# A change to a kernel

A Trainium2 kernel in Tile for eight cores. Each change is traced through the code before it is run; then its result is given, and at the end why.

## The reference

~~~python
import numpy as np
import jax
import jax.numpy as jnp
def _softmax(x, axis=-1):
    return jax.nn.softmax(x, axis=axis)
def _gelu(x):
    return jax.nn.gelu(x, approximate=True)
def _silu(x):
    return jax.nn.silu(x)
def _sigmoid(x):
    return jax.nn.sigmoid(x)
def _layernorm(x, axis=-1, eps=1e-05):
    m = jnp.mean(x, axis=axis, keepdims=True)
    v = jnp.var(x, axis=axis, keepdims=True)
    return (x - m) / jnp.sqrt(v + eps)
def _scatter_add(tgt, idx, src, axis=0):
    return tgt.at[idx].add(src)
def _segment_sum(src, seg, n):
    return jax.ops.segment_sum(src, seg, n)
kernel_name = 'mk_seq_preln_d1_jaxref_r8_f338ad'
def setup_float32(seed: int=0):
    np.random.seed(seed)
    _w = jnp.asarray
    def _L0_attn_setup():
        import jax, jax.numpy as jnp
        import numpy as np
        B, S, E, H, D = (4, 256, 128, 16, 64)
        def _large_negative_number(dtype):
            return jnp.asarray(-0.7 * jnp.finfo(dtype).max, dtype=dtype)
        key = jax.random.key(0)
        k1, k2, k3 = jax.random.split(key, 3)
        x = jax.random.normal(k1, (B, S, E), dtype=jnp.float32)
        qkv_w = jax.random.normal(k2, (E, H, 3 * D), dtype=jnp.float32) * (1.0 / np.sqrt(E))
        qkv_b = jnp.zeros((H, 3 * D), dtype=jnp.float32)
        out_w = jax.random.normal(k3, (H, D, E), dtype=jnp.float32) * (1.0 / np.sqrt(H * D))
        out_b = jnp.zeros((E,), dtype=jnp.float32)
        return {'x': x, 'qkv_w': qkv_w, 'qkv_b': qkv_b, 'out_w': out_w, 'out_b': out_b}
    _L0_attn_in = _L0_attn_setup()
    def _L0_ffn_setup():
        import jax, jax.numpy as jnp
        import numpy as np
        TOP_K = 2
        def _ffn(x, gw, uw, dw):
            return jax.nn.silu(x @ gw.T) * (x @ uw.T) @ dw.T
        key = jax.random.key(0)
        ks = jax.random.split(key, 8)
        w = lambda k, shape: jax.random.normal(k, shape, jnp.float32) * 0.02
        return dict(x=jax.random.normal(ks[0], (4, 256, 128), jnp.float32), gate_w=w(ks[1], (8, 128)), expert_gate=w(ks[2], (8, 352, 128)), expert_up=w(ks[3], (8, 352, 128)), expert_down=w(ks[4], (8, 128, 352)), shared_gate=w(ks[5], (352, 128)), shared_up=w(ks[6], (352, 128)), shared_down=w(ks[7], (128, 352)))
    _L0_ffn_in = _L0_ffn_setup()
    _d = {'L0_attn_x': _L0_attn_in['x'], 'L0_attn_qkv_w': _L0_attn_in['qkv_w'], 'L0_attn_qkv_b': _L0_attn_in['qkv_b'], 'L0_attn_out_w': _L0_attn_in['out_w'], 'L0_attn_out_b': _L0_attn_in['out_b'], 'L0_ffn_gate_w': _L0_ffn_in['gate_w'], 'L0_ffn_expert_gate': _L0_ffn_in['expert_gate'], 'L0_ffn_expert_up': _L0_ffn_in['expert_up'], 'L0_ffn_expert_down': _L0_ffn_in['expert_down'], 'L0_ffn_shared_gate': _L0_ffn_in['shared_gate'], 'L0_ffn_shared_up': _L0_ffn_in['shared_up'], 'L0_ffn_shared_down': _L0_ffn_in['shared_down']}
    _x0 = _d['L0_attn_x']
    _d['L0_attn_x'] = jax.random.normal(jax.random.fold_in(jax.random.key(0), 1), (1, 2048, 128), dtype=_x0.dtype)
    del _x0
    return _d
def reference_float32(L0_attn_x, L0_attn_qkv_w, L0_attn_qkv_b, L0_attn_out_w, L0_attn_out_b, L0_ffn_gate_w, L0_ffn_expert_gate, L0_ffn_expert_up, L0_ffn_expert_down, L0_ffn_shared_gate, L0_ffn_shared_up, L0_ffn_shared_down):
    def _L0_attn_ref(x, qkv_w, qkv_b, out_w, out_b):
        import jax, jax.numpy as jnp
        import numpy as np
        B, S, E, H, D = (4, 256, 128, 16, 64)
        def _large_negative_number(dtype):
            return jnp.asarray(-0.7 * jnp.finfo(dtype).max, dtype=dtype)
        qkv = jnp.einsum('bse,ehd->bshd', x, qkv_w) + qkv_b
        q, k, v = jnp.split(qkv, 3, axis=-1)
        logits = jnp.einsum('bqhd,bkhd->bhqk', q, k)
        logits = logits / jnp.sqrt(jnp.asarray(q.shape[-1], logits.dtype))
        mask = jnp.tril(jnp.ones((q.shape[1], q.shape[1]), dtype=jnp.bool_))
        logits = jnp.where(mask, logits, _large_negative_number(logits.dtype))
        probs = jax.nn.softmax(logits, axis=-1)
        attn = jnp.einsum('bhqk,bkhd->bqhd', probs, v)
        return jnp.einsum('bqhd,hde->bqe', attn, out_w) + out_b
    def _L0_ffn_ref(x, gate_w, expert_gate, expert_up, expert_down, shared_gate, shared_up, shared_down):
        import jax, jax.numpy as jnp
        import numpy as np
        TOP_K = 2
        def _ffn(x, gw, uw, dw):
            return jax.nn.silu(x @ gw.T) * (x @ uw.T) @ dw.T
        B, S, H = x.shape
        xf = x.reshape(-1, H)
        T = xf.shape[0]
        E = expert_gate.shape[0]
        shared = _ffn(xf, shared_gate, shared_up, shared_down)
        logits = xf @ gate_w.T
        probs = jax.nn.softmax(logits, axis=-1)
        topw, topi = jax.lax.top_k(probs, TOP_K)
        topw = topw / (topw.sum(-1, keepdims=True) + 1e-20)
        comb = jnp.zeros((T, E), xf.dtype).at[jnp.arange(T)[:, None], topi].add(topw)
        def body(acc, ws):
            gw, uw, dw, wcol = ws
            return (acc + _ffn(xf, gw, uw, dw) * wcol[:, None], None)
        routed, _ = jax.lax.scan(body, jnp.zeros_like(xf), (expert_gate, expert_up, expert_down, comb.T))
        return (shared + routed).reshape(B, S, H)
    x = L0_attn_x
    x = x + _L0_attn_ref(_layernorm(x, axis=-1), L0_attn_qkv_w, L0_attn_qkv_b, L0_attn_out_w, L0_attn_out_b)
    x = x + _L0_ffn_ref(_layernorm(x, axis=-1), L0_ffn_gate_w, L0_ffn_expert_gate, L0_ffn_expert_up, L0_ffn_expert_down, L0_ffn_shared_gate, L0_ffn_shared_up, L0_ffn_shared_down)
    return x
_drawn_inputs = setup_float32
def setup_float32(seed=0):
    import zlib
    import numpy as np
    out = dict(_drawn_inputs(seed))
    spreads = {'L0_attn_qkv_b': (0.0, 0.1), 'L0_attn_out_b': (0.0, 0.1)}
    factors = {'L0_ffn_gate_w': 8.0,
     'L0_ffn_expert_gate': 8.0,
     'L0_ffn_expert_up': 8.0,
     'L0_ffn_expert_down': 8.0,
     'L0_ffn_shared_gate': 5.962,
     'L0_ffn_shared_up': 5.923,
     'L0_ffn_shared_down': 5.963}
    for name, (base, spread) in spreads.items():
        noise = np.random.default_rng([zlib.crc32(name.encode()), seed]).standard_normal(out[name].shape)
        drawn = base * np.exp(spread * noise) if base else spread * noise
        out[name] = jnp.asarray(drawn.astype(out[name].dtype))
    for name, factor in factors.items():
        out[name] = (out[name] * factor).astype(out[name].dtype)
    return out
def setup_inputs():
    return {k: jnp.asarray(v).astype(jnp.bfloat16) for k, v in setup_float32(0).items()}
def reference(**inputs):
    out = reference_float32(**{k: v.astype(jnp.float32) for k, v in inputs.items()})
    return jax.tree.map(lambda v: v.astype(jnp.bfloat16), out)
~~~

## The kernel

This version passes the check below.

~~~python
from contextlib import ExitStack
from concourse import mybir
import concourse.bass as bass
BF = mybir.dt.bfloat16
HF = mybir.dt.float16
F32 = mybir.dt.float32
U32 = mybir.dt.uint32
ACT = mybir.ActivationFunctionType
ALU = mybir.AluOpType
ET = mybir.EngineType
W8 = ("core_a", "core_b", "hbm")
GRP = [list(range(8))]
def input_shard_spec():
    return {
        "L0_attn_qkv_w": (None, W8, None),
        "L0_attn_qkv_b": (W8, None),
        "L0_ffn_expert_gate": (W8, None, None),
        "L0_ffn_expert_up": (W8, None, None),
        "L0_ffn_expert_down": (W8, None, None),
    }
def kernel(tc, ins, outs):
    nc = tc.nc
    st = ExitStack()
    x = ins["L0_attn_x"]
    out = outs[0]
    V, A, PE, GP, SP = nc.vector, nc.scalar, nc.tensor, nc.gpsimd, nc.sync
    C_ = st.enter_context(tc.sbuf_pool(name="const", bufs=1))
    Wk = st.enter_context(tc.sbuf_pool(name="work", bufs=2))
    psM = st.enter_context(tc.psum_pool(name="psM", bufs=2))
    psS = st.enter_context(tc.psum_pool(name="psS", bufs=2))
    xnT = C_.tile([128, 2048], HF, name="xnT0")
    xnTc = [None] + [C_.tile([128, 8, 64], HF, name=f"xnT{c}") for c in (1, 2, 3)]
    recvA = C_.tile([128, 8, 128], HF, name="recvA")
    recv2 = C_.tile([128, 8, 64], HF, name="recv2")
    recv3 = C_.tile([128, 8, 64], HF, name="recv3")
    wall = C_.tile([128, 8, 1152], BF, name="wall")
    finA = C_.tile([128, 8, 128], BF, name="finA")
    fin2 = C_.tile([64, 8, 128], BF, name="fin2")
    fin3 = C_.tile([64, 8, 128], BF, name="fin3")
    sched = tc.manual_schedule(engines={ET.PE, ET.Activation, ET.DVE, ET.Pool, ET.SP})
    sched.__enter__()
    A.preload_act_table_set("natural_log_exp_and_others")
    x0 = C_.tile([128, 4, 128], BF, name="x0")
    xsrc = x[0, 0:512, :].rearrange("(t p) e -> p t e", p=128)
    wqkv = C_.tile([128, 3, 2, 64], BF, name="wqkv")
    bqn = C_.tile([3, 2, 64], BF, name="bqn")
    xo1 = C_.tile([64, 1, 128], BF, name="xo1")
    xo23 = C_.tile([128, 1, 128], BF, name="xo23")
    pidA = A.partition_id()
    own = lambda c, p: x[0, bass.ds(p * 64 + 512 * c, 64), :]
    A.dma_start(out=xo1[:, 0, :], in_=own(1, pidA))
    for i in range(2):
        SP.dma_start(out=x0[:, 2 * i:2 * i + 2, :], in_=xsrc[:, 2 * i:2 * i + 2, :])
    for h in range(2):
        SP.dma_start(out=wqkv[:, :, h, :], in_=ins["L0_attn_qkv_w"][:, h, :].rearrange("e (k d) -> e k d", k=3))
    SP.dma_start(out=bqn[:], in_=ins["L0_attn_qkv_b"][:, :].rearrange("h (k d) -> k h d", k=3))
    pidS = SP.partition_id()
    SP.dma_start(out=xo23[0:64, 0, :], in_=own(2, pidS))
    SP.dma_start(out=xo23[64:128, 0, :], in_=own(3, pidS))
    nat = {}
    for nm, pre in (("e", "L0_ffn_expert_"), ("s", "L0_ffn_shared_")):
        for k, w in enumerate(("gate", "up")):
            src = ins[pre + w]
            src = src[0, :, :] if nm == "e" else src[:, :]
            t = C_.tile([88, 4, 128], BF, name=f"nat_{nm}{w}")
            SP.dma_start(out=t[:], in_=src.rearrange("(b p) e -> p b e", p=88))
            nat[nm, k] = t
        src = ins[pre + "down"]
        src = src[0, :, :] if nm == "e" else src[:, :]
        t = C_.tile([128, 352], BF, name=f"nat_{nm}down")
        SP.dma_start(out=t[:], in_=src)
        nat[nm, 2] = t
    wo = C_.tile([128, 8, 128], BF, name="wo")
    SP.dma_start(out=wo[:], in_=ins["L0_attn_out_w"][:, :, :].rearrange("(r h) d e -> (h d) r e", h=2))
    gwn = C_.tile([8, 128], BF, name="gwn")
    SP.dma_start(out=gwn[:], in_=ins["L0_ffn_gate_w"][:, :])
    obb = C_.tile([128, 128], BF, name="obb")
    SP.dma_start(out=obb[:], in_=ins["L0_attn_out_b"][:].unsqueeze(0).to_broadcast([128, 128]))
    xo = C_.tile([128, 3, 128], BF, name="xo")
    for c in range(4):
        dst = xo[64 * c:64 * c + 64, 0, :] if c < 2 else xo[0:64, c - 1, :]
        SP.dma_start(out=dst, in_=own(c, pidS))
    warm = C_.tile([128, 512], BF, name="warm")
    V.memset(warm[:], 0.0)
    idh = C_.tile([128, 128], HF, name="idh")
    idb = C_.tile([128, 128], BF, name="idb")
    eps = C_.tile([128, 1], F32, name="eps")
    V.memset(eps[:], 1e-5)
    idf = C_.tile([128, 128], F32, name="idf")
    GP.memset(idf[:], 0.0)
    GP.affine_select(out=idf[:], in_=idf[:], pattern=[[-1, 128]], compare_op=ALU.not_equal, fill=1.0, base=0,
                     channel_multiplier=1)
    GP.tensor_copy(out=idh[:], in_=idf[:])
    GP.tensor_copy(out=idb[:], in_=idf[:])
    VA = C_.tile([128, 16, 2, 65], HF, name="VA")
    GP.memset(VA[:, :, :, 64:65], 1.0)
    mhalf = C_.tile([128, 2], F32, name="mhalf")
    GP.memset(mhalf[:], -0.5)
    wsh = C_.tile([128, 1152], BF, name="wsh")
    wmine = C_.tile([128, 1152], BF, name="wmine")
    GP.memset(wmine[:], 0.0)
    GP.memset(wsh[:], 0.0)
    iot = C_.tile([128, 8], F32, name="iot")
    GP.iota(iot[:], pattern=[[1, 8]], base=0, channel_multiplier=0, allow_small_or_imprecise_dtypes=True)
    cvec = C_.tile([128, 8], F32, name="cvec")
    GP.memset(cvec[:], 1e-20)
    GP.memset(cvec[:, 0:2], 1.0)
    cstack = ExitStack()
    cc = cstack.enter_context(tc.collective(
        replica_groups=GRP,
        shared_outs=[t[:] for t in (*xnTc[1:], recvA, recv2, recv3, wall, finA, fin2, fin3)], sems=11))
    sems = list(cc.sems)
    nsem = [0]
    def bcast(dst, src, **kw):
        k = nsem[0]
        nsem[0] += 1
        n = cc.remote_dma_broadcast_einops(dst, src, remote_sem=sems[k], **kw)
        cc.wait_inc(sems[k], n, acquire=[dst])
    wps = psM.tile([128, 512], F32, name="wps", tag="acc1", bufs=1)
    def warmup(n, w=128):
        for i in range(n):
            PE.matmul(wps[:, 0:w], lhsT=warm[:, 0:128], rhs=warm[:, 0:w], start=True, stop=True)
    def stats(src, mv, i, n=128):
        sts = Wk.tile([128, 6], F32, name="sts", bufs=4)
        V.bn_stats(out=sts[0:n, :], in_=src)
        V.bn_aggr(out=mv[0:n, i, :], in_=sts[0:n, :])
    def rstd_act(mv, rs, nt, n=128):
        lnv = Wk.tile([128, 4], F32, name="lnv", bufs=4)
        A.activation(out=lnv[0:n, 0:nt], in_=mv[0:n, 0:nt, 1], func=ACT.Ln, bias=eps[0:n, :])
        A.activation(out=rs[0:n, 0:nt], in_=lnv[0:n, 0:nt], func=ACT.Exp, scale=-0.5)
    def norm(eng, dst, src, mv, rs, i, n=128):
        eng.tensor_scalar(out=dst, in0=src, scalar1=mv[0:n, i, 0:1], scalar2=rs[0:n, i:i + 1], op0=ALU.subtract,
                          op1=ALU.mult)
    QT = C_.tile([128, 2048], HF, name="QT")
    KT = C_.tile([128, 2048], HF, name="KT")
    bq = C_.tile([128, 3], F32, name="bq")
    wq = [wqkv[:, k, :, :].rearrange("p h d -> p (h d)") for k in range(3)]
    def proj_k(cols, src):
        n = cols.stop - cols.start
        pk = psM.tile([128, 512], F32, name="pk", tag="misc")
        PE.matmul(pk[:, 0:n], lhsT=wq[1], rhs=src, start=True, stop=True)
        V.tensor_scalar_add(out=KT[:, cols], in0=pk[:, 0:n], scalar1=bq[:, 1:2])
    def proj_q(cols, src, act=False):
        n = cols.stop - cols.start
        pq = psM.tile([128, 512], F32, name="pq", tag="misc")
        PE.matmul(pq[:, 0:n], lhsT=wq[0], rhs=src, start=True, stop=True)
        if act:
            A.activation(out=QT[:, cols], in_=pq[:, 0:n], func=ACT.Identity, bias=bq[:, 0:1])
        else:
            V.tensor_scalar_add(out=QT[:, cols], in0=pq[:, 0:n], scalar1=bq[:, 0:1])
    def proj_v(t0, srcs):
        n = len(srcs)
        pv = psM.tile([128, 4, 2, 64], F32, name="pv", tag="misc")
        for i, s in enumerate(srcs):
            PE.matmul(pv[:, i, :, :], lhsT=s, rhs=wq[2], start=True, stop=True)
        V.tensor_copy(out=VA[:, t0:t0 + n, :, 0:64], in_=pv[:, 0:n])
    mv0 = C_.tile([128, 4, 2], F32, name="mv0")
    rs0 = C_.tile([128, 4], F32, name="rs0")
    mvo = C_.tile([128, 2, 2], F32, name="mvo")
    V.memset(mvo[:], 1.0)
    rso = C_.tile([128, 2], F32, name="rso")
    xn0 = C_.tile([128, 4, 128], HF, name="xn0")
    warmup(9, 512)
    for t in range(2):
        stats(x0[:, t, :], mv0, t)
    rstd_act(mv0[:, 0:2, :], rs0[:, 0:2], 2)
    for t in range(2, 4):
        stats(x0[:, t, :], mv0, t)
    rstd_act(mv0[:, 2:4, :], rs0[:, 2:4], 2)
    xno = C_.tile([128, 2, 128], HF, name="xno")
    xto = C_.tile([128, 2, 128], HF, name="xto")
    tps = []
    for i in range(2):
        for t in (2 * i, 2 * i + 1):
            norm(V, xn0[:, t, :], x0[:, t, :], mv0, rs0, t)
        if i == 0:
            stats(xo1[:, 0, :], mvo, 0, 64)
            rstd_act(mvo[:, 0:1, :], rso[:, 0:1], 1, 64)
        tp = psM.tile([128, 2, 128], HF, name="tp", tag="misc")
        for t in range(2):
            PE.transpose(tp[:, t, :], xn0[:, 2 * i + t, :], idh[:])
        warmup(3)
        tps.append(tp)
    norm(V, xno[0:64, 0, :], xo1[:, 0, :], mvo, rso, 0, 64)
    tpb = psM.tile([128, 3], BF, name="tpb", tag="acc0", bufs=1)
    PE.transpose(tpb[:], bqn[:].rearrange("p h d -> p (h d)"), idb[0:3, 0:3])
    V.tensor_copy(out=bq[:], in_=tpb[:])
    for i in range(2):
        A.copy(out=xnT[:, 256 * i:256 * i + 256], in_=tps[i][:].rearrange("p a b -> p (a b)"))
    def own_T(i):
        n = 64 if i == 0 else 128
        tp = psM.tile([128, 128], HF, name="tpo", tag="misc")
        PE.transpose(tp[:, 0:n], xno[0:n, i, :], idh[0:n, 0:n])
        V.tensor_copy(out=xto[:, i, 0:n], in_=tp[:, 0:n])
        for j, c in enumerate((1,) if i == 0 else (2, 3)):
            bcast(xnTc[c][:], xto[:, i, 64 * j:64 * j + 64], repeat="R p f -> S p R f")
    for i in range(2):
        t = psS.tile([128, 2, 512], F32, name="kq", tag="s")
        cols = slice(256 * i, 256 * i + 256)
        PE.matmul(t[:, 0, 0:256], lhsT=wq[1], rhs=xnT[:, cols], start=True, stop=True)
        PE.matmul(t[:, 1, 0:256], lhsT=wq[0], rhs=xnT[:, cols], start=True, stop=True)
        warmup(2)
        if i == 0:
            V.tensor_scalar_add(out=KT[:, cols], in0=t[:, 0, 0:256], scalar1=bq[:, 1:2])
            A.activation(out=QT[:, cols], in_=t[:, 1, 0:256], func=ACT.Identity, bias=bq[:, 0:1])
            own_T(0)
        else:
            V.tensor_scalar_add(out=QT[:, cols], in0=t[:, 1, 0:256], scalar1=bq[:, 0:1])
            V.tensor_scalar_add(out=KT[:, cols], in0=t[:, 0, 0:256], scalar1=bq[:, 1:2])
    warmup(6)
    def own23():
        stats(xo23[:, 0, :], mvo, 1)
        ve = C_.tile([128, 1], F32, name="veo")
        V.tensor_scalar_add(out=ve[:], in0=mvo[:, 1, 1:2], scalar1=1e-5)
        GP.tensor_tensor(out=rso[:, 1:2], in0=ve[:], in1=mhalf[:, 0:1], op=ALU.pow)
    def own23n():
        norm(V, xno[:, 1, :], xo23[:, 0, :], mvo, rso, 1)
    def xchunk(c):
        s = xnTc[c][:].rearrange("p r j -> p (r j)")
        return s
    def tri(c, half):
        k, qo = 4 * c + 2 * half, 256 * half
        segs = []
        for h in range(2):
            o = 128 + 384 * h
            segs += [(h, k, qo, 256, o), (h, k + 1, qo + 128, 128, o + 256)]
        return dict(c=c, segs=segs, lo=128, hi=896, mask=True)
    groups = []
    for c in range(4):
        gl = [tri(c, 0),
              dict(c=c, segs=[(h, 4 * c + i, 256, 256, 512 * h + 256 * i) for h in range(2) for i in range(2)], lo=0,
                   hi=1024, mask=False),
              tri(c, 1)]
        for kb in range(4 * c):
            gl.append(dict(c=c, segs=[(h, kb, 0, 512, 512 * h) for h in range(2)], lo=0, hi=1024, mask=False))
        gl[-1]["last"] = True
        groups += gl
    accs = [[None, None] for _ in range(4)]
    Pp = st.enter_context(tc.sbuf_pool(name="P", bufs=4))
    def emit_S(g):
        s = psS.tile([128, 1024], F32, name="s", tag="s")
        n = len(g["segs"]) // 2
        for i in range(n):
            for h in range(2):
                (hh, kb, qo, w, o) = g["segs"][h * n + i]
                PE.matmul(s[:, o:o + w], lhsT=KT[64 * h:64 * h + 64, 128 * kb:128 * kb + 128],
                          rhs=QT[64 * h:64 * h + 64, 512 * g["c"] + qo:512 * g["c"] + qo + w], start=True, stop=True)
        p = Pp.tile([128, 1024], BF, name="p")
        lo, hi = g["lo"], g["hi"]
        A.activation(out=p[:, lo:hi], in_=s[:, lo:hi], func=ACT.Exp, scale=0.125)
        if g["mask"]:
            for o in (128, 384):
                ap = p[:, 128:896].rearrange("p (h q) -> p h q", h=2)[:, :, o - 128:o]
                GP.affine_select(out=ap, in_=ap, pattern=[[0, 2], [1, 128]], compare_op=ALU.is_ge, fill=0.0, base=0,
                                 channel_multiplier=-1)
        g["p"] = p
    def emit_PV(g):
        c = g["c"]
        for (h, kb, qo, w, o) in g["segs"]:
            for i in range(w // 128):
                t = qo // 128 + i
                b = t // 2
                first = accs[c][b] is None
                if first:
                    accs[c][b] = psM.tile([128, 2, 2, 65], F32, name=f"acc{b}", tag=f"acc{b}", bufs=1)
                PE.matmul(accs[c][b][:, t % 2, h, :], lhsT=g["p"][:, o + 128 * i:o + 128 * i + 128],
                          rhs=VA[:, kb, h, :], start=first, stop=g.get("last", False), skip_group_check=True)
    Ons = {}
    def finish1(c):
        On = Wk.tile([128, 4, 128], HF, name="On")
        rc = Wk.tile([128, 2, 4], F32, name="rc")
        for i in range(2):
            a = accs[c][i]
            V.reciprocal(out=rc[:, i, :], in_=a[:, :, :, 64].rearrange("p a b -> p (a b)"))
            V.tensor_tensor(out=On[:, 2 * i:2 * i + 2, :].rearrange("p t (h d) -> p (t h) d", h=2),
                            in0=a[:, :, :, 0:64].rearrange("p t h d -> p (t h) d"),
                            in1=rc[:, i, :].unsqueeze(2).to_broadcast([128, 4, 64]), op=ALU.mult)
        Ons[c] = On
    def finish2(c):
        tp = psM.tile([128, 4, 128], HF, name="otp", tag="misc")
        for t in range(4):
            PE.transpose(tp[:, t, :], Ons[c][:, t, :], idh[:])
        snd = Wk.tile([128, 8, 64], HF, name="snd")
        V.tensor_scalar_add(out=snd[:].rearrange("p a b -> p (a b)"), in0=tp[:].rearrange("p a b -> p (a b)"),
                            scalar1=bq[:, 2:3])
        dst = (recvA[:, :, 0:64], recvA[:, :, 64:128], recv2[:], recv3[:])[c]
        bcast(dst, snd[:], rearrange="R p S f -> S p R f")
    gwT = C_.tile([128, 8], F32, name="gwT")
    def gate_w():
        ps = psM.tile([128, 8], BF, name="gtp", tag="misc")
        PE.transpose(ps[:], gwn[:], idb[0:8, 0:8])
        V.tensor_copy(out=gwT[:], in_=ps[:])
    def weights(nm, dst):
        ps = psM.tile([128, 2, 4, 88], BF, name="wtp", tag="misc")
        for k in range(2):
            for b in range(4):
                PE.transpose(ps[:, k, b, :], nat[nm, k][:, b, :], idb[0:88, 0:88])
        V.tensor_copy(out=dst[:, 0:768].rearrange("p (k f) -> p k f", k=2)[:, :, 0:352],
                      in_=ps[:].rearrange("p k b f -> p k (b f)"))
        ps2 = psM.tile([128, 3, 128], BF, name="wtp2", tag="misc")
        for b in range(3):
            n = 128 if b < 2 else 96
            PE.transpose(ps2[0:n, b, :], nat[nm, 2][:, 128 * b:128 * b + n], idb[:])
        V.tensor_copy(out=dst[:, 768:1024], in_=ps2[:, 0:2, :].rearrange("p a b -> p (a b)"))
        V.tensor_copy(out=dst[0:96, 1024:1152], in_=ps2[0:96, 2, :])
    xr = C_.tile([128, 3, 128], F32, name="xr")
    def residual():
        for k in range(3):
            n = 128 if k == 0 else 64
            GP.tensor_tensor(out=xr[0:n, k, :], in0=xo[0:n, k, :], in1=obb[0:n, :], op=ALU.add)
    NT = (128, 64, 64)
    S_ = [dict() for _ in range(3)]
    def oproj(k, split=True):
        n = NT[k]
        rv = (recvA, recv2, recv3)[k]
        ps = psM.tile([128, 128], F32, name="op", tag="misc")
        for r in range(8):
            PE.matmul(ps[0:n, :], lhsT=rv[:, r, :], rhs=wo[:, r, :], start=(r == 0), stop=(r == 7))
        y = C_.tile([128, 128], F32, name=f"y{k}")
        V.tensor_tensor(out=y[0:n, :], in0=ps[0:n, :], in1=xr[0:n, k, :], op=ALU.add)
        mv = C_.tile([128, 1, 2], F32, name=f"mvy{k}")
        stats(y[0:n, :], mv, 0, n)
        rs = C_.tile([128, 1], F32, name=f"rsy{k}")
        ve = C_.tile([128, 1], F32, name=f"vey{k}")
        V.tensor_scalar_add(out=ve[0:n, :], in0=mv[0:n, 0, 1:2], scalar1=1e-5)
        GP.tensor_tensor(out=rs[0:n, :], in0=ve[0:n, :], in1=mhalf[0:n, 0:1], op=ALU.pow)
        S_[k].update(y=y, mv=mv, rs=rs)
    def ln2(k):
        n = NT[k]
        x2f = C_.tile([128, 128], F32, name=f"x2f{k}")
        norm(V, x2f[0:n, :], S_[k]["y"][0:n, :], S_[k]["mv"], S_[k]["rs"], 0, n)
        S_[k].update(x2f=x2f)
        if k < 2:
            x2b = C_.tile([128, 128], BF, name=f"x2b{k}")
            GP.tensor_copy(out=x2b[0:n, :], in_=x2f[0:n, :])
            S_[k].update(x2b=x2b)
    def x2T(k):
        n = NT[k]
        x2f = S_[k]["x2f"]
        tp = psM.tile([128, 128], F32, name="x2t", tag="misc")
        PE.transpose(tp[:, 0:n], x2f[0:n, :], idf[0:n, 0:n])
        xTf = C_.tile([128, 128], F32, name=f"xTf{k}")
        xTb = C_.tile([128, 128], BF, name=f"xTb{k}")
        V.tensor_copy(out=xTb[:, 0:n], in_=tp[:, 0:n])
        if k < 2:
            V.tensor_copy(out=xTf[:, 0:n], in_=tp[:, 0:n])
        else:
            A.copy(out=xTf[:, 0:n], in_=tp[:, 0:n])
        S_[k].update(xTf=xTf, xTb=xTb)
    Tg = lambda k, nm, f, dt=F32: C_.tile([128, f], dt, name=f"{nm}{k}")
    def gating1(k):
        n = NT[k]
        ps = psM.tile([128, 8], F32, name="lg", tag="misc")
        PE.matmul(ps[0:n, :], lhsT=S_[k]["xTf"][:, 0:n], rhs=gwT[:], start=True, stop=True)
        lg, m8, dm, ix, ixf = Tg(k, "lgs", 8), Tg(k, "m8", 8), Tg(k, "dm", 8), Tg(k, "ix", 8, U32), Tg(k, "ixf", 2)
        V.tensor_copy(out=lg[0:n], in_=ps[0:n])
        V.max(out=m8[0:n], in_=lg[0:n])
        V.tensor_scalar(out=dm[0:n], in0=m8[0:n], scalar1=m8[0:n, 0:1], scalar2=None, op0=ALU.subtract)
        V.max_index(out=ix[0:n], in_max=m8[0:n], in_values=lg[0:n])
        V.tensor_copy(out=ixf[0:n], in_=ix[0:n, 0:2])
        oh = Tg(k, "oh", 8)
        V.tensor_scalar(out=oh[0:n], in0=iot[0:n], scalar1=ixf[0:n, 1:2], scalar2=None, op0=ALU.is_equal)
        S_[k].update(dm=dm, ixf=ixf, oh=oh)
    def gating2(k):
        n = NT[k]
        e8 = Tg(k, "e8", 8)
        if k < 2:
            A.activation(out=e8[0:n], in_=S_[k]["dm"][0:n], func=ACT.Exp)
        else:
            t, num, den = Tg(k, "th", 8), Tg(k, "num", 8), Tg(k, "den", 8)
            A.activation(out=t[0:n], in_=S_[k]["dm"][0:n], func=ACT.Tanh, scale=0.5)
            V.tensor_scalar(out=den[0:n], in0=t[0:n], scalar1=-1.0, scalar2=1.0, op0=ALU.mult, op1=ALU.add)
            V.tensor_scalar_add(out=num[0:n], in0=t[0:n], scalar1=1.0)
            V.reciprocal(out=den[0:n], in_=den[0:n])
            V.tensor_tensor(out=e8[0:n], in0=num[0:n], in1=den[0:n], op=ALU.mult)
        S_[k].update(e8=e8)
    def gating3(k):
        n = NT[k]
        e8, ixf, oh = S_[k]["e8"], S_[k]["ixf"], S_[k]["oh"]
        d, dd, rd = Tg(k, "d", 1), Tg(k, "dd", 8), Tg(k, "rd", 1)
        wa, wb, wc = Tg(k, "wa", 8), Tg(k, "wb", 8), Tg(k, "wc", 8, F32 if k == 2 else BF)
        V.scalar_tensor_tensor(out=dd[0:n], in0=e8[0:n], scalar=1.0, in1=cvec[0:n], op0=ALU.mult, op1=ALU.mult,
                               accum_out=d[0:n])
        V.tensor_scalar(out=wa[0:n], in0=iot[0:n], scalar1=ixf[0:n, 0:1], scalar2=e8[0:n, 0:1], op0=ALU.is_equal,
                        op1=ALU.mult)
        V.reciprocal(out=rd[0:n], in_=d[0:n])
        V.scalar_tensor_tensor(out=wb[0:n], in0=oh[0:n], scalar=e8[0:n, 1:2], in1=wa[0:n], op0=ALU.mult, op1=ALU.add)
        V.tensor_scalar_mul(out=wc[0:n], in0=wb[0:n], scalar1=rd[0:n])
        S_[k].update(wc=wc)
        if k == 2:
            return
        dg = C_.tile([128, 8, n], BF, name=f"dg{k}")
        eng = GP if k == 0 else V
        eng.tensor_tensor(out=dg[0:n], in0=idb[0:n, 0:n].unsqueeze(1).to_broadcast([n, 8, n]),
                          in1=wc[0:n].unsqueeze(2).to_broadcast([n, 8, n]), op=ALU.mult)
        S_[k].update(dg=dg)
    def scaled(k, i):
        n = NT[k]
        if i == 0:
            S_[k]["xw"] = C_.tile([128, 8, n], BF, name=f"xw{k}")
        step = 512 // n
        e0 = step * i
        px = psM.tile([128, step, n], F32, name="px", tag="misc")
        PE.matmul(px[:], lhsT=S_[k]["x2b"][0:n, :], rhs=S_[k]["dg"][0:n, e0:e0 + step, :], start=True, stop=True)
        V.tensor_copy(out=S_[k]["xw"][:, e0:e0 + step, :], in_=px[:])
    W = lambda e, lo, n: wsh[:, lo:lo + n] if e == 8 else wall[:, e, lo:lo + n]
    BL = [(e, b) for e in [8] + list(range(8)) for b in range(3)]
    US = [C_.tile([128, 27, NT[k]], BF, name=f"us{k}") for k in range(2)]
    def up(k, i0):
        n = NT[k]
        step = 512 // n
        bl = BL[i0:i0 + step]
        pu = psM.tile([128, step, n], F32, name="pu", tag="misc")
        for i, (e, b) in enumerate(bl):
            PE.matmul(pu[:, i, :], lhsT=W(e, 384 + 128 * b, 128),
                      rhs=S_[k]["xTb"][:, 0:n] if e == 8 else S_[k]["xw"][:, e, :], start=True, stop=True)
        V.tensor_copy(out=US[k][:, i0:i0 + len(bl), :], in_=pu[:, 0:len(bl), :])
    def gate(k, i0):
        n = NT[k]
        step = 1024 // n
        bl = BL[i0:i0 + step]
        m = len(bl)
        g = psS.tile([128, step, n], F32, name="g", tag="s")
        for i, (e, b) in enumerate(bl):
            PE.matmul(g[:, i, :], lhsT=W(e, 128 * b, 128), rhs=S_[k]["xTb"][:, 0:n], start=True, stop=True)
        sl = Wk.tile([128, step, n], BF, name="sl", tag="sl", bufs=3)
        A.activation(out=sl[:, 0:m, :], in_=g[:, 0:m, :], func=ACT.Silu)
        return sl, m
    def hmul(k, i0, sl, m):
        n = NT[k]
        h = Wk.tile([128, 1024 // n, n], BF, name="h", tag="h", bufs=3)
        V.tensor_tensor(out=h[:, 0:m, :], in0=sl[:, 0:m, :], in1=US[k][:, i0:i0 + m, :], op=ALU.mult)
        return h
    def down(k, i0, h, m):
        n = NT[k]
        for i in range(m):
            e, b = BL[i0 + i]
            PE.matmul(py[0:n, k, :], lhsT=h[:, i, :], rhs=W(e, 768 + 128 * b, 128), start=(i0 + i == 0),
                      stop=(i0 + i == 26), skip_group_check=True)
    def out_store(k):
        n = NT[k]
        o = C_.tile([128, 128], BF, name=f"o{k}")
        V.tensor_tensor(out=o[0:n, :], in0=py[0:n, k, :], in1=S_[k]["y"][0:n, :], op=ALU.add)
        fin = (finA, fin2, fin3)[k]
        bcast(fin[:], o[0:n, :], repeat="R p f -> S p R f")
        if k == 0:
            for c in range(2):
                SP.dma_start(out=out[0, 512 * c:512 * c + 512, :].rearrange("(r j) e -> j r e", r=8),
                             in_=fin[64 * c:64 * c + 64, :, :])
        else:
            c = k + 1
            SP.dma_start(out=out[0, 512 * c:512 * c + 512, :].rearrange("(r j) e -> j r e", r=8), in_=fin[:])
    extras = {}
    def add(step, fn, *a):
        extras.setdefault(step, []).append(lambda: fn(*a))
    cs = lambda c: slice(512 * c, 512 * c + 512)
    pieces = lambda c: [xchunk(c)[:, 128 * i:128 * i + 128] for i in range(4)]
    add(0, proj_v, 0, [xnT[:, 0:128], xnT[:, 128:256]])
    add(0, proj_v, 2, [xnT[:, 256:384], xnT[:, 384:512]])
    add(0, warmup, 6)
    add(1, lambda: proj_k(cs(1), xchunk(1)))
    add(1, lambda: proj_q(cs(1), xchunk(1), act=True))
    add(1, own23)
    add(2, own23n)
    add(3, weights, "e", wmine)
    add(3, lambda: proj_v(4, pieces(1)))
    add(4, own_T, 1)
    add(5, lambda: bcast(wall[:], wmine[:], repeat="R p f -> S p R f"))
    add(5, finish2, 0)
    add(6, lambda: proj_k(cs(2), xchunk(2)))
    add(7, lambda: proj_q(cs(2), xchunk(2)))
    add(8, lambda: proj_v(8, pieces(2)))
    add(9, gate_w)
    add(9, residual)
    add(12, finish2, 1)
    add(13, lambda: proj_k(cs(3), xchunk(3)))
    add(14, lambda: proj_q(cs(3), xchunk(3)))
    add(15, oproj, 0)
    add(16, lambda: proj_v(12, pieces(3)))
    add(17, ln2, 0)
    add(18, weights, "s", wsh)
    add(18, x2T, 0)
    add(19, gating1, 0)
    add(20, gating2, 0)
    add(21, gating3, 0)
    add(23, finish2, 2)
    add(24, scaled, 0, 0)
    add(25, scaled, 0, 1)
    add(26, oproj, 1)
    add(27, ln2, 1)
    add(28, x2T, 1)
    add(29, gating1, 1)
    add(30, gating2, 1)
    add(31, gating3, 1)
    add(33, scaled, 1, 0)
    for j, sp in enumerate((26, 27, 28, 29, 30, 31, 32)):
        add(sp, up, 0, 4 * j)
    for j, sp in enumerate((34, 34, 35, 35)):
        add(sp, up, 1, 8 * j)
    N = len(groups)
    k, n = 2, 64
    T2 = S_[2]
    for i in range(N + 2):
        if i < N:
            emit_S(groups[i])
        if i == N:
            A.preload_act_table_set("silu_and_others")
            q0 = gate(0, 0)
        if i >= 2:
            g = groups[i - 2]
            emit_PV(g)
            if g.get("last"):
                finish1(g["c"])
        for fn in extras.get(i, []):
            fn()
    py = psM.tile([128, 3, 128], F32, name="py", tag="acc0", bufs=1)
    q1 = gate(0, 8)
    finish2(3)
    q2 = gate(0, 16)
    h0 = hmul(0, 0, *q0)
    down(0, 0, h0, 8)
    h1 = hmul(0, 8, *q1)
    q3 = gate(0, 24)
    oproj(2)
    down(0, 8, h1, 8)
    q4 = gate(1, 0)
    ln2(2)
    h2 = hmul(0, 16, *q2)
    x2T(2)
    down(0, 16, h2, 8)
    q5 = gate(1, 16)
    def g3(i0):
        bl = BL[i0:i0 + 8]
        m = len(bl)
        s = psS.tile([128, 2, 8, n], F32, name="gu", tag="s")
        for i, (e, b) in enumerate(bl):
            PE.matmul(s[:, 0, i, :], lhsT=W(e, 128 * b, 128), rhs=T2["xTb"][:, 0:n], start=True, stop=True)
        sl = Wk.tile([128, 8, n], BF, name="sl3", tag="sl3", bufs=4)
        A.activation(out=sl[:, 0:m, :], in_=s[:, 0, 0:m, :], func=ACT.Silu)
        for i, (e, b) in enumerate(bl):
            PE.matmul(s[:, 1, i, :], lhsT=W(e, 384 + 128 * b, 128), rhs=T2["xTb"][:, 0:n], start=True, stop=True)
        return s, sl, m
    def h3(q):
        s, sl, m = q
        h = Wk.tile([128, 8, n], BF, name="h3", tag="h3", bufs=4)
        V.tensor_tensor(out=h[:, 0:m, :], in0=sl[:, 0:m, :], in1=s[:, 1, 0:m, :], op=ALU.mult)
        return h
    D = [psM.tile([128, 4, 128], F32, name="D0", tag="acc1", bufs=1), None]
    Ds = C_.tile([64, 8, 128], BF, name="Ds")
    def down3(i0, h):
        for i in range(len(BL[i0:i0 + 8])):
            e, b = BL[i0 + i]
            if e == 8:
                dst, first = py[0:n, 2, :], b == 0
            else:
                dst, first = D[e // 4][0:n, e % 4, :], (e % 4 == 0 and b == 0)
            PE.matmul(dst, lhsT=h[:, i, :], rhs=W(e, 768 + 128 * b, 128), start=first, stop=(e < 8 and b == 2),
                      skip_group_check=True)
    def scale(e):
        src, w = D[e // 4][0:n, e % 4, :], T2["wc"][0:n, e:e + 1]
        if e % 2:
            V.tensor_scalar_mul(out=Ds[:, e, :], in0=src, scalar1=w)
        else:
            A.activation(out=Ds[:, e, :], in_=src, func=ACT.Copy, scale=w)
    def combine(e):
        PE.matmul(py[0:n, 2, :], lhsT=idb[0:n, 0:n], rhs=Ds[:, e, :], start=False, stop=(e == 7),
                  skip_group_check=True)
    h3_ = hmul(0, 24, *q3)
    gating1(2)
    h4 = hmul(1, 0, *q4)
    down(0, 24, h3_, 3)
    qa = g3(0)
    down(1, 0, h4, 16)
    h5 = hmul(1, 16, *q5)
    qb = g3(8)
    ha = h3(qa)
    down(1, 16, h5, 11)
    gating2(2)
    down3(0, ha)
    hb = h3(qb)
    qc = g3(16)
    out_store(0)
    out_store(1)
    D[1] = psM.tile([128, 4, 128], F32, name="D1", tag="misc")
    down3(8, hb)
    qd = g3(24)
    gating3(2)
    hc = h3(qc)
    for e in range(4):
        scale(e)
    down3(16, hc)
    hd = h3(qd)
    down3(24, hd)
    for e in range(4, 8):
        scale(e)
    for e in range(8):
        combine(e)
    out_store(2)
    sched.__exit__(None, None, None)
    cstack.close()
    st.close()
~~~

## The check

Each version is built for the chip and then run in the instruction-level simulator with its race detector on. The run must end, and the outputs must be finite and agree with the reference within bounds. A version can fail by a data race, a semaphore race, a deadlock, NaN or inf, wrong values, a read of memory that it has not written, or a refusal by the build. The simulator fills memory that was never written with NaN and refuses most reads of bytes that still belong to an earlier tile. Tile gives a tile its slot at its first write; tiles of one tag take their slots in the order in which the code first writes them, while other ready work may be reordered; a deadlock over slots is found when the kernel is built. The race detector takes semaphore waits and drains, with what follows from them, as order. Queue order serves between TensorE's matmuls and transposes, except in the row-tile case below; on another engine it does not order a compute instruction's write after an earlier compute instruction's read, whatever the distance. It also counts as data races, when nothing orders them, two engines on one PSUM bank and 32-partition quadrant, reads included; two matmuls from different row tiles of one tiling mode into one bank and quadrant; and two Pool instructions in which different Q7 cores both read or both write the same 16 partitions, the cores being counted from each operand's start partition. A wait on an engine's compute instruction covers its earlier compute instructions. Most reads of SBUF or PSUM bytes last written under another tensor's name are refused, padding included.

## Change 1, to the kernel above

~~~diff
--- before.py
+++ after.py
@@ -102,6 +102,11 @@
     GP.memset(wsh[:], 0.0)
     iot = C_.tile([128, 8], F32, name="iot")
     GP.iota(iot[:], pattern=[[1, 8]], base=0, channel_multiplier=0, allow_small_or_imprecise_dtypes=True)
+    iot2 = C_.tile([128, 8], F32, name="iot2")
+    GP.tensor_copy(out=iot2[0:64, :], in_=iot[0:64, :])
+    GP.tensor_scalar(out=iot2[64:128, :], in0=iot[64:128, :], scalar1=4.0, scalar2=None, op0=ALU.add)
+    id2 = C_.tile([128, 64], BF, name="id2")
+    GP.tensor_tensor(out=id2[:], in0=idb[:, 0:64], in1=idb[:, 64:128], op=ALU.add)
     cvec = C_.tile([128, 8], F32, name="cvec")
     GP.memset(cvec[:], 1e-20)
     GP.memset(cvec[:, 0:2], 1.0)
@@ -256,24 +261,23 @@
         g["p"] = p
     def emit_PV(g):
         c = g["c"]
-        for (h, kb, qo, w, o) in g["segs"]:
-            for i in range(w // 128):
-                t = qo // 128 + i
-                b = t // 2
-                first = accs[c][b] is None
-                if first:
-                    accs[c][b] = psM.tile([128, 2, 2, 65], F32, name=f"acc{b}", tag=f"acc{b}", bufs=1)
-                PE.matmul(accs[c][b][:, t % 2, h, :], lhsT=g["p"][:, o + 128 * i:o + 128 * i + 128],
-                          rhs=VA[:, kb, h, :], start=first, stop=g.get("last", False), skip_group_check=True)
+        todo = [(qo // 128 + i, h, kb, o + 128 * i) for (h, kb, qo, w, o) in g["segs"] for i in range(w // 128)]
+        for (t, h, kb, o) in sorted(todo, key=lambda z: (z[0] // 2, z[2])):
+            b = t // 2
+            first = accs[c][b] is None
+            if first:
+                accs[c][b] = psM.tile([128, 2, 2, 65], F32, name=f"acc{b}", tag=f"acc{b}", bufs=1)
+            PE.matmul(accs[c][b][:, t % 2, h, :], lhsT=g["p"][:, o:o + 128],
+                      rhs=VA[:, kb, h, :], start=first, stop=g.get("last", False), skip_group_check=True)
     Ons = {}
     def finish1(c):
         On = Wk.tile([128, 4, 128], HF, name="On")
         rc = Wk.tile([128, 2, 4], F32, name="rc")
         for i in range(2):
-            a = accs[c][i]
-            V.reciprocal(out=rc[:, i, :], in_=a[:, :, :, 64].rearrange("p a b -> p (a b)"))
+            V.reciprocal(out=rc[:, i, :], in_=accs[c][i][:, :, :, 64].rearrange("p a b -> p (a b)"))
+        for i in range(2):
             V.tensor_tensor(out=On[:, 2 * i:2 * i + 2, :].rearrange("p t (h d) -> p (t h) d", h=2),
-                            in0=a[:, :, :, 0:64].rearrange("p t h d -> p (t h) d"),
+                            in0=accs[c][i][:, :, :, 0:64].rearrange("p t h d -> p (t h) d"),
                             in1=rc[:, i, :].unsqueeze(2).to_broadcast([128, 4, 64]), op=ALU.mult)
         Ons[c] = On
     def finish2(c):
@@ -345,12 +349,12 @@
         if k < 2:
             V.tensor_copy(out=xTf[:, 0:n], in_=tp[:, 0:n])
         else:
-            A.copy(out=xTf[:, 0:n], in_=tp[:, 0:n])
+            A.copy(out=xTf[:].rearrange("p (a b) -> p a b", a=2), in_=tp[:, 0:n].unsqueeze(1).to_broadcast([128, 2, n]))
         S_[k].update(xTf=xTf, xTb=xTb)
     Tg = lambda k, nm, f, dt=F32: C_.tile([128, f], dt, name=f"{nm}{k}")
     def gating1(k):
-        n = NT[k]
-        ps = psM.tile([128, 8], F32, name="lg", tag="misc")
+        n = NT[k] if k < 2 else 128
+        ps = psM.tile([128, 8], F32, name="lg", tag="misc" if k < 2 else "acc1", bufs=2 if k < 2 else 1)
         PE.matmul(ps[0:n, :], lhsT=S_[k]["xTf"][:, 0:n], rhs=gwT[:], start=True, stop=True)
         lg, m8, dm, ix, ixf = Tg(k, "lgs", 8), Tg(k, "m8", 8), Tg(k, "dm", 8), Tg(k, "ix", 8, U32), Tg(k, "ixf", 2)
         V.tensor_copy(out=lg[0:n], in_=ps[0:n])
@@ -359,10 +363,10 @@
         V.max_index(out=ix[0:n], in_max=m8[0:n], in_values=lg[0:n])
         V.tensor_copy(out=ixf[0:n], in_=ix[0:n, 0:2])
         oh = Tg(k, "oh", 8)
-        V.tensor_scalar(out=oh[0:n], in0=iot[0:n], scalar1=ixf[0:n, 1:2], scalar2=None, op0=ALU.is_equal)
+        V.tensor_scalar(out=oh[0:n], in0=(iot if k < 2 else iot2)[0:n], scalar1=ixf[0:n, 1:2], scalar2=None, op0=ALU.is_equal)
         S_[k].update(dm=dm, ixf=ixf, oh=oh)
     def gating2(k):
-        n = NT[k]
+        n = NT[k] if k < 2 else 128
         e8 = Tg(k, "e8", 8)
         if k < 2:
             A.activation(out=e8[0:n], in_=S_[k]["dm"][0:n], func=ACT.Exp)
@@ -375,13 +379,13 @@
             V.tensor_tensor(out=e8[0:n], in0=num[0:n], in1=den[0:n], op=ALU.mult)
         S_[k].update(e8=e8)
     def gating3(k):
-        n = NT[k]
+        n = NT[k] if k < 2 else 128
         e8, ixf, oh = S_[k]["e8"], S_[k]["ixf"], S_[k]["oh"]
         d, dd, rd = Tg(k, "d", 1), Tg(k, "dd", 8), Tg(k, "rd", 1)
         wa, wb, wc = Tg(k, "wa", 8), Tg(k, "wb", 8), Tg(k, "wc", 8, F32 if k == 2 else BF)
         V.scalar_tensor_tensor(out=dd[0:n], in0=e8[0:n], scalar=1.0, in1=cvec[0:n], op0=ALU.mult, op1=ALU.mult,
                                accum_out=d[0:n])
-        V.tensor_scalar(out=wa[0:n], in0=iot[0:n], scalar1=ixf[0:n, 0:1], scalar2=e8[0:n, 0:1], op0=ALU.is_equal,
+        V.tensor_scalar(out=wa[0:n], in0=(iot if k < 2 else iot2)[0:n], scalar1=ixf[0:n, 0:1], scalar2=e8[0:n, 0:1], op0=ALU.is_equal,
                         op1=ALU.mult)
         V.reciprocal(out=rd[0:n], in_=d[0:n])
         V.scalar_tensor_tensor(out=wb[0:n], in0=oh[0:n], scalar=e8[0:n, 1:2], in1=wa[0:n], op0=ALU.mult, op1=ALU.add)
@@ -426,10 +430,10 @@
         sl = Wk.tile([128, step, n], BF, name="sl", tag="sl", bufs=3)
         A.activation(out=sl[:, 0:m, :], in_=g[:, 0:m, :], func=ACT.Silu)
         return sl, m
-    def hmul(k, i0, sl, m):
+    def hmul(k, i0, sl, m, eng=V):
         n = NT[k]
         h = Wk.tile([128, 1024 // n, n], BF, name="h", tag="h", bufs=3)
-        V.tensor_tensor(out=h[:, 0:m, :], in0=sl[:, 0:m, :], in1=US[k][:, i0:i0 + m, :], op=ALU.mult)
+        eng.tensor_tensor(out=h[:, 0:m, :], in0=sl[:, 0:m, :], in1=US[k][:, i0:i0 + m, :], op=ALU.mult)
         return h
     def down(k, i0, h, m):
         n = NT[k]
@@ -437,10 +441,11 @@
             e, b = BL[i0 + i]
             PE.matmul(py[0:n, k, :], lhsT=h[:, i, :], rhs=W(e, 768 + 128 * b, 128), start=(i0 + i == 0),
                       stop=(i0 + i == 26), skip_group_check=True)
-    def out_store(k):
-        n = NT[k]
+    def out_store(k, src=None):
+        n = NT[k]
+        src = py[0:n, k, :] if src is None else src[:]
         o = C_.tile([128, 128], BF, name=f"o{k}")
-        V.tensor_tensor(out=o[0:n, :], in0=py[0:n, k, :], in1=S_[k]["y"][0:n, :], op=ALU.add)
+        V.tensor_tensor(out=o[0:n, :], in0=src, in1=S_[k]["y"][0:n, :], op=ALU.add)
         fin = (finA, fin2, fin3)[k]
         bcast(fin[:], o[0:n, :], repeat="R p f -> S p R f")
         if k == 0:
@@ -500,101 +505,119 @@
     N = len(groups)
     k, n = 2, 64
     T2 = S_[2]
-    for i in range(N + 2):
-        if i < N:
+    starts = [0, 3, 10, 21, N]
+    batches = [list(range(j, min(j + 2, starts[c + 1]))) for c in range(4) for j in range(starts[c], starts[c + 1], 2)]
+    prev = []
+    for bt in batches + [[]]:
+        for i in bt:
             emit_S(groups[i])
-        if i == N:
+        if not bt:
             A.preload_act_table_set("silu_and_others")
             q0 = gate(0, 0)
-        if i >= 2:
-            g = groups[i - 2]
-            emit_PV(g)
-            if g.get("last"):
-                finish1(g["c"])
-        for fn in extras.get(i, []):
-            fn()
+        for j in prev:
+            emit_PV(groups[j])
+            if groups[j].get("last"):
+                finish1(groups[j]["c"])
+            for fn in extras.get(j + 2, []):
+                fn()
+        if not prev:
+            for j in (0, 1):
+                for fn in extras.get(j, []):
+                    fn()
+        prev = bt
     py = psM.tile([128, 3, 128], F32, name="py", tag="acc0", bufs=1)
     q1 = gate(0, 8)
     finish2(3)
     q2 = gate(0, 16)
     h0 = hmul(0, 0, *q0)
-    down(0, 0, h0, 8)
     h1 = hmul(0, 8, *q1)
     q3 = gate(0, 24)
+    down(0, 0, h0, 8)
     oproj(2)
+    q4 = gate(1, 0)
     down(0, 8, h1, 8)
-    q4 = gate(1, 0)
+    h2 = hmul(0, 16, *q2)
     ln2(2)
-    h2 = hmul(0, 16, *q2)
+    q5 = gate(1, 16)
+    down(0, 16, h2, 8)
     x2T(2)
-    down(0, 16, h2, 8)
-    q5 = gate(1, 16)
-    def g3(i0):
+    h3_ = hmul(0, 24, *q3)
+    h4 = hmul(1, 0, *q4, eng=GP)
+    h5 = hmul(1, 16, *q5, eng=GP)
+    def downT(i0, h, m):
+        for i in range(m):
+            e, b = BL[i0 + i]
+            PE.matmul(py[:, 1, 0:64], lhsT=W(e, 768 + 128 * b, 128), rhs=h[:, i, :], start=False,
+                      stop=(i0 + i == 26), skip_group_check=True)
+    xTb2 = T2["xTb"][:, 0:n]
+    def g3(s, j0, j1, i0):
+        for i in range(i0 + j0, i0 + j1):
+            e, b = BL[i]
+            PE.matmul(s[:, i - i0, :], lhsT=W(e, 128 * b, 128), rhs=xTb2, start=True, stop=True)
+        sl = Wk.tile([128, 8, n], BF, name="sl3", tag="sl3", bufs=4)
+        A.activation(out=sl[:, 0:j1 - j0, :], in_=s[:, j0:j1, :], func=ACT.Silu)
+        return sl, j1 - j0
+    def u3(i0):
         bl = BL[i0:i0 + 8]
-        m = len(bl)
-        s = psS.tile([128, 2, 8, n], F32, name="gu", tag="s")
+        s = psM.tile([128, 8, n], F32, name="u3", tag="misc")
         for i, (e, b) in enumerate(bl):
-            PE.matmul(s[:, 0, i, :], lhsT=W(e, 128 * b, 128), rhs=T2["xTb"][:, 0:n], start=True, stop=True)
-        sl = Wk.tile([128, 8, n], BF, name="sl3", tag="sl3", bufs=4)
-        A.activation(out=sl[:, 0:m, :], in_=s[:, 0, 0:m, :], func=ACT.Silu)
-        for i, (e, b) in enumerate(bl):
-            PE.matmul(s[:, 1, i, :], lhsT=W(e, 384 + 128 * b, 128), rhs=T2["xTb"][:, 0:n], start=True, stop=True)
-        return s, sl, m
-    def h3(q):
-        s, sl, m = q
+            PE.matmul(s[:, i, :], lhsT=W(e, 384 + 128 * b, 128), rhs=xTb2, start=True, stop=True)
+        return s
+    def h3(q, s):
+        sl, m = q
         h = Wk.tile([128, 8, n], BF, name="h3", tag="h3", bufs=4)
-        V.tensor_tensor(out=h[:, 0:m, :], in0=sl[:, 0:m, :], in1=s[:, 1, 0:m, :], op=ALU.mult)
+        V.tensor_tensor(out=h[:, 0:m, :], in0=sl[:, 0:m, :], in1=s[:, 0:m, :], op=ALU.mult)
         return h
-    D = [psM.tile([128, 4, 128], F32, name="D0", tag="acc1", bufs=1), None]
-    Ds = C_.tile([64, 8, 128], BF, name="Ds")
+    Ds = C_.tile([128, 4, 128], BF, name="Ds")
     def down3(i0, h):
         for i in range(len(BL[i0:i0 + 8])):
             e, b = BL[i0 + i]
             if e == 8:
-                dst, first = py[0:n, 2, :], b == 0
+                dst, first = py[0:n, 2, :], False
             else:
-                dst, first = D[e // 4][0:n, e % 4, :], (e % 4 == 0 and b == 0)
+                p = 64 * (e // 4)
+                dst, first = D[p:p + n, e % 4, :], (e % 4 == 0 and b == 0)
             PE.matmul(dst, lhsT=h[:, i, :], rhs=W(e, 768 + 128 * b, 128), start=first, stop=(e < 8 and b == 2),
                       skip_group_check=True)
-    def scale(e):
-        src, w = D[e // 4][0:n, e % 4, :], T2["wc"][0:n, e:e + 1]
-        if e % 2:
-            V.tensor_scalar_mul(out=Ds[:, e, :], in0=src, scalar1=w)
+    ga = psS.tile([128, 16, n], F32, name="ga", tag="s")
+    gb = psS.tile([128, 16, n], F32, name="gb", tag="s")
+    qa = g3(ga, 0, 8, 0)
+    gating1(2)
+    ua = u3(0)
+    qb = g3(ga, 8, 16, 0)
+    ub = u3(8)
+    down(0, 24, h3_, 3)
+    ha = h3(qa, ua)
+    gating2(2)
+    qc = g3(gb, 0, 8, 16)
+    qd = g3(gb, 8, 11, 16)
+    D = psM.tile([128, 4, 128], F32, name="D", tag="acc1", bufs=1)
+    hb = h3(qb, ub)
+    gating3(2)
+    uc = u3(16)
+    down3(0, ha)
+    out_store(0)
+    downT(0, h4, 16)
+    ud = u3(24)
+    down3(8, hb)
+    hc = h3(qc, uc)
+    hd = h3(qd, ud)
+    downT(16, h5, 11)
+    down3(16, hc)
+    down3(24, hd)
+    yT = C_.tile([128, 64], F32, name="yT")
+    A.copy(out=yT[:], in_=py[:, 1, 0:64])
+    pyt = psM.tile([64, 128], F32, name="pyt", tag="misc")
+    PE.transpose(pyt[:], yT[:], idf[:])
+    out_store(1, pyt)
+    for j in range(4):
+        w = T2["wc"][:, j:j + 1]
+        if j % 2:
+            V.tensor_scalar_mul(out=Ds[:, j, :], in0=D[:, j, :], scalar1=w)
         else:
-            A.activation(out=Ds[:, e, :], in_=src, func=ACT.Copy, scale=w)
-    def combine(e):
-        PE.matmul(py[0:n, 2, :], lhsT=idb[0:n, 0:n], rhs=Ds[:, e, :], start=False, stop=(e == 7),
-                  skip_group_check=True)
-    h3_ = hmul(0, 24, *q3)
-    gating1(2)
-    h4 = hmul(1, 0, *q4)
-    down(0, 24, h3_, 3)
-    qa = g3(0)
-    down(1, 0, h4, 16)
-    h5 = hmul(1, 16, *q5)
-    qb = g3(8)
-    ha = h3(qa)
-    down(1, 16, h5, 11)
-    gating2(2)
-    down3(0, ha)
-    hb = h3(qb)
-    qc = g3(16)
-    out_store(0)
-    out_store(1)
-    D[1] = psM.tile([128, 4, 128], F32, name="D1", tag="misc")
-    down3(8, hb)
-    qd = g3(24)
-    gating3(2)
-    hc = h3(qc)
-    for e in range(4):
-        scale(e)
-    down3(16, hc)
-    hd = h3(qd)
-    down3(24, hd)
-    for e in range(4, 8):
-        scale(e)
-    for e in range(8):
-        combine(e)
+            A.activation(out=Ds[:, j, :], in_=D[:, j, :], func=ACT.Copy, scale=w)
+    for j in range(4):
+        PE.matmul(py[0:n, 2, :], lhsT=id2[:], rhs=Ds[:, j, :], start=False, stop=(j == 3), skip_group_check=True)
     out_store(2)
     sched.__exit__(None, None, None)
     cstack.close()
~~~

### Trace

1. The diff, in order.
 - Pool setup: new `iot2` (copy on partitions 0:64, plus 4 on 64:128) and `id2`, the sum of the two halves of `idb`.
 - `emit_PV`: same matmuls, sorted by bank then key block. `finish1`: both reciprocals first.
 - `x2T(2)`: the ScalarE copy writes 64 columns twice into `xTf`.
 - Gating for k=2: 128 rows, `iot2`, `lg` in tag `acc1`.
 - `hmul` gains `eng`; `out_store` gains `src`.
 - Main loop: groups in pairs, extras keyed `j + 2`.
 - Tail: `downT` with a transposed product, `g3`/`u3` split, one `D` on 128 partitions, four scalings, `id2` combine.

2. Do the Pool additions break the core rule? `GP.tensor_scalar(out=iot2[64:128, :], in0=iot[64:128, :]` starts both operands at 64, so cores 0–3 serve partitions 64–127. The copy serves 0–63 with cores 0–3. The two share no partition in either `iot` or `iot2`, so there is no read-read or write-write pair between these two. The iota wrote rows 64–127 with other cores; that is a read after write on a tracked tile, and the language orders RAW with a semaphore. The readers of `iot2` are on VectorE. `id2` uses full-height operands; `id2[p, m]` is 1 exactly for m = p mod 64. All operands are in SBUF.

3. Does sorting break accumulation? For tri(c,0), bank 0 receives offsets 128, 256, 512, 640, 384, 768. The first carries `start=True`, the others find clear bits and overwrite or add. Group 1 opens bank 1 in the same way. Every (t, h, kb) triple remains. Within an accumulator only the summation order changes.

4. Loop by hand: group counts are 3, 7, 11, 15, so starts are 0, 3, 10, 21, 36. Trip one: S0, S1, extras 0 and 1 (`prev` empty). Trip two, [2]: S2, PV0, extras 2, PV1, extras 3. Trip three, [3,4]: S3, S4, PV2, finish1(0), extras 4. S3 needs KT and QT of chunk 1, from extras 1, already written. PV3 needs `proj_v(4)` from extras 3, also earlier.
 Middle: [10,11] needs extras 6 and 7, run after PV4 and PV5. `finish2(1)`, extras 12, follows PV10, while finish1(1) was at PV9. [21,22] needs extras 13 and 14, long done; extras 23 follow PV21, while finish1(2) was at PV20.
 Last: [35] runs PV33, PV34 and extras 35, 36; the empty trip does the preload, `gate(0, 0)`, PV35 and finish1(3). The largest key used is 35, so no extra is lost.

5. Slots in that loop: can `P` with four buffers stall? At most two new and two pending `p` tiles live together; the batch before was consumed by PE instructions emitted earlier. Tag `s` has two slots and each exp is emitted straight after its matmuls. The last `warmup` (extras 0) precedes the first write of acc1 in PV1. No cycle arises.

6. Broadcast counters: own_T takes sems 0, then 1 and 2; `wall` 3; finish2 4 to 7; out_store 8 to 10. Eleven, as allotted, and each is used once.

7. Tail, tags `sl` and `h`, three buffers each. `sl` of q3 needs hmul(0,0), already emitted; q4 needs h1; q5 needs h2: each emitted before. `h3_` needs `down(0, 0, h0, 8)`, h4 needs `down(0, 8, ...)`, h5 needs `down(0, 16, ...)`: all earlier on PE. h4 and h5 read `sl` and `US[1]`, both SBUF, which Pool may access; the pow for `oproj(2)` is ahead of them on Pool, so VectorE's `ln2(2)` is not held behind h4.

8. Tags `misc` and `s` in the tail. misc order: otp, op, x2t, ua, ub, uc, ud, pyt. uc waits for `ha`, ud for `hb`, pyt for `hc`; each is emitted earlier. `ga` and `gb` take the slots of q4 and q5 after their Silu. `s[:, 0:8, :]` is 8·64·4 = 2048 bytes, one bank; the second half is the other bank. The last indices are 16+10 = 26, inside BL. `acc1`: lg follows finish1(3), D follows the VectorE copy of lg.

9. Bits in `py`, one bank. `down(0, 0, ...)` starts on all 128 partitions, clearing the whole bank in four quadrants. Is `start=False` safe for `py[:, 1, 0:64]`? Its columns 128–191 were untouched since, so the first block overwrites and the next 26 add. Likewise `py[0:n, 2, :]` for e=8 overwrites, then adds. No later start touches this bank, so the `id2` matmuls accumulate on it. The PSUM page of the Trainium skill gives this behaviour: clear bits overwrite, set bits add. `out_store(0)` reads mid-bank from VectorE, but bank tracking orders it against PE.

10. D: e=0 starts quadrants 0 and 1, e=4 starts quadrants 2 and 3 through `D[p:p+n, ...]` with p=64. Does the second start erase the first half? The page's zero region is the bank times the quadrants written, so no. Output at partition 64 with M=64 is a legal column tile (TensorE page); K is 128, so no row tiles are involved. All four columns of both halves are written before the scalings.

11. Values. `xTf` holds tokens 0–63 twice, so the lg rows repeat. On rows 64–127 `iot2` column j equals j+4, so `wc[:, j]` is expert j below and j+4 above, matching D. The e8 and d sums are unaffected. `id2` adds rows m and m+64: the routed sum. `cvec`, `iot2` and all new scalar columns exist on 128 rows.

12. Transposed k=1: lhsT is W (f by e), rhs is h (f by 64), giving e by token. ScalarE copies it to `yT` after the last `downT`; `PE.transpose(pyt[:], yT[:], idf[:])` gives [64,128] fp32, and VectorE adds `y`. Only one operand is in PSUM. Both readers of D in the scalings (VectorE, ScalarE) share a bank, which tracking serialises. Names and `n` = 64 hold.

13. Cross-engine order in the tail: PE waits on Pool for h4 only at downT, and Pool then waits on earlier PE, ScalarE and VectorE work. Tanh waits for `dm`, queued ahead of `ha` on VectorE. No cycle.

14. No fault was found. The riskiest access is the upper-half D write with its own start, closed by `p = 64 * (e // 4)` and the quadrant-wise zero region; next is the start-free `downT`, closed by the bank-wide start in `down(0, 0, h0, 8)`. The forecast is a pass.

Verdict before the run: it passes the check (chance of passing: 80 in 100).

### Result

The version passed the check.

## Why change 1 passed

A near version gave wrong values:

~~~text
AssertionError: relative error 2.174828e-01 > 2e-2
assert 0.21748282241360542 < 0.02
~~~

From that version to this one:

~~~diff
--- before.py
+++ after.py
@@ -548,5 +548,5 @@
         for i in range(m):
             e, b = BL[i0 + i]
-            PE.matmul(py[:, 1, 0:64], lhsT=W(e, 768 + 128 * b, 128), rhs=h[:, i, :], start=(i0 + i == 0),
+            PE.matmul(py[:, 1, 0:64], lhsT=W(e, 768 + 128 * b, 128), rhs=h[:, i, :], start=False,
                       stop=(i0 + i == 26), skip_group_check=True)
     xTb2 = T2["xTb"][:, 0:n]
@@ -574,5 +574,5 @@
             e, b = BL[i0 + i]
             if e == 8:
-                dst, first = py[0:n, 2, :], b == 0
+                dst, first = py[0:n, 2, :], False
             else:
                 p = 64 * (e // 4)
~~~

The riskiest place is the accumulator bank `py`, where three groups share one PSUM bank. In this version `down3(0, ha)` writes the shared expert's three blocks into `py[0:n, 2, :]` before `downT(0, h4, 16)` opens `py[:, 1, 0:64]`. The routed sum is added to that partial only at the end, by the `id2` matmuls with `start=False`.

The deciding rule is the Trainium skill's PSUM page: a start clears the has-written bits, not the data, of the whole 2 KiB bank on every quadrant it writes. A later matmul without start overwrites where the bit is clear.

In the near version `downT` carried `start=(i0 + i == 0)`. That matmul writes 128 partitions, so it cleared the bits of columns 256–383 while they held the finished shared-expert sum. The first `id2` matmul then overwrote that sum. The message gives only a relative error of 0.217; the lost term is the cause that the code shows.

With `start=False`, the bank-wide clear of `down(0, 0, h0, 8)` serves all three groups: the first `downT` block finds clear bits and overwrites, the next 26 add, and the shared sum keeps its bits. The kernel before the change put `down3(0, ha)` after `down(1, 16, h5, 11)`, so no start followed the shared sum there.

On a chip. No chip run of this version is shown, and a pass in the simulator leaves that open.

The trace in hindsight. The forecast was right. Step 9 decided it: "No later start touches this bank, so the `id2` matmuls accumulate on it." The near run shows what one such start costs. One sentence of step 3 is false, without effect on the verdict: it says that within an accumulator the summation order changes, but within each head the segments of every group were already in ascending key block, so the sort keeps the order of the sums for each (t, h) and only changes how the matmuls of the two heads and of the two banks interleave. Recounted: starts 0, 3, 10, 21, 36; eleven counters; largest extras key 35; 27 `downT` blocks in columns 128–191. The pass settles, for the simulator, the slot order in tags `misc`, `s` and `h`, the lower and upper halves of `D`, and the pair on Pool around `iot2`. Step 14 ranked the `D` write first; the near failure was in the bank it named next.

To carry over. When a change reorders accumulation groups that share a PSUM bank, list every start in that bank in issue order. Check that none that writes the group's quadrants falls between a group's partial sum and the later matmuls that must add to it, even in other columns.
